# A change to a kernel

A Trainium2 kernel in raw Bass for eight cores. Each change is traced through the code before it is run; then its result is given, and at the end why.

## The inputs

From the reference program:

~~~python
kernel_name = 'mk_hybrid_d1_jaxref_1024_0c121e'
~~~

The reference program's inputs, by name, type and shape, before any split over the cores:

~~~text
L0_attn_a_x: float32 [8, 4096, 1024]
L0_attn_a_Wq: float32 [2048, 1024]
L0_attn_a_Wkv_down: float32 [64, 1024]
L0_attn_a_Wk_up: float32 [2048, 64]
L0_attn_a_Wv_up: float32 [2048, 64]
L0_attn_a_Wo: float32 [1024, 2048]
L0_attn_b_W_A: float32 [1024, 1024]
L0_attn_b_W_B: float32 [1024, 1024]
L0_attn_b_W_C: float32 [1024, 1024]
L0_ffn_signatures_raw: float32 [64, 1024]
L0_ffn_knot_values: float32 [8]
L0_ffn_temperature: float32 [1]
L0_ffn_compress_w1: float32 [1024, 256]
L0_ffn_compress_b1: float32 [256]
L0_ffn_compress_w2: float32 [256, 2]
L0_ffn_compress_b2: float32 [2]
L0_ffn_spline_w1: float32 [64, 2, 16]
L0_ffn_spline_b1: float32 [64, 16]
L0_ffn_spline_w2: float32 [64, 16, 1]
L0_ffn_spline_b2: float32 [64, 1]
L0_ffn_directions: float32 [64, 1024]
L0_ffn_norm_gamma: float32 [1024]
L0_ffn_norm_beta: float32 [1024]
L0_ffn_output_scale: float32 [1]
~~~

## The kernel

This version passes the check below. Parts that the changes do not touch are left out, as marked.

~~~python
import numpy as np
from contextlib import ExitStack
import concourse.bass as bass
import concourse.mybir as mybir
from concourse.bass_utils import run_bass_kernel_spmd
F32 = mybir.dt.float32
BF16 = mybir.dt.bfloat16
AF = mybir.ActivationFunctionType
ALU = mybir.AluOpType
AX = mybir.AxisListType
T = 4096
D = 1024
# ... lines 13 to 26 left out
def build_nc():
    nc = bass.Bass("TRN2", target_bir_lowering=False)
    I = {}
    def inp(name, shape, dt=F32):
        I[name] = nc.dram_tensor(name, shape, dt, kind="ExternalInput").ap()
# ... lines 32 to 44 left out
    xout = nc.dram_tensor("xout", [T, D], F32, kind="ExternalOutput").ap()
    xres = nc.dram_tensor("xres", [T, D], F32, kind="Internal").ap()
# ... lines 47 to 53 left out
    with ExitStack() as stack:
# ... lines 55 to 58 left out
        idn_b = sbt("idn_b", [128, 128], BF16)
# ... lines 60 to 81 left out
        mhalfv = sbt("mhalfv", [128, 2])
# ... lines 83 to 92 left out
        s1A, ssA, m2A, veA, rsA, nbA = [sbt(f"lnA{i}", [128, 2]) for i in range(6)]
        s1B, ssB, m2B, veB, rsB, muB = [sbt(f"lnB{i}", [128, 2]) for i in range(6)]
        s1C, ssC, m2C, veC, rsC, nbC = [sbt(f"lnC{i}", [128, 2]) for i in range(6)]
        cps = sbt("cps", [128, 4])
        cpt = sbt("cpt", [128, 4])
# ... lines 98 to 109 left out
        ohT = sbt("ohT", [64, 256], BF16)
        hm1 = sbt("hm1", [128, 32])
        hm2 = sbt("hm2", [128, 32])
        mgs = sbt("mgs", [128, 4])
        mag = sbt("mag", [128, 2])
        BIG1 = sbt("BIG1", [128, 32768], BF16)
        BIG2 = sbt("BIG2", [128, 32768], BF16)
        WA = sbt("WA", [128, 16384], BF16)
        SCR = sbt("SCR", [128, 6144])
        SCB = sbt("SCB", [128, 8192], BF16)
        psA = pst("psA", [128, 2048])
        psB = pst("psB", [128, 2048])
        psA_b = psA.bitcast(BF16)
        psB_b = psB.bitcast(BF16)
        S = {n: stack.enter_context(nc.semaphore(n)) for n in SEMS}
# ... lines 125 to 228 left out
        OTp = BIG2[:, 4 * T:8 * T]
# ... lines 230 to 577 left out
        def pe_item(t, x, q):
# ... lines 579 to 607 left out
            else:
# ... lines 609 to 614 left out
                if r < 16:
                    hh, mc = divmod(r, 8)
# ... lines 617 to 721 left out
        def dve_item(v, x):
# ... lines 723 to 726 left out
            elif kind == "s":
# ... lines 728 to 731 left out
                if h:
                    v.wait_ge(S["fb_v"], x + 1)
                    v.scalar_tensor_tensor(JK[jn(a) % 2], VB, 1.0, VB, ALU.mult, ALU.mult,
                                           accum_out=spv[:, w:w + 1]).then_inc(S["sp_j"], 1)
# ... lines 736 to 740 left out
            else:
# ... lines 742 to 744 left out
                if r < 16:
                    hh, mc = divmod(r, 8)
                    dst = lev_out(l)[1][:, mc * 1024 + hh * 512:mc * 1024 + (hh + 1) * 512]
# ... lines 748 to 757 left out
        def dve_spec_dot(v, i, c):
# ... lines 759 to 761 left out
            v.scalar_tensor_tensor(JK[q % 2], WSP[w][:, c * 1024:(c + 1) * 1024], 1.0, VB, ALU.mult, ALU.mult,
                                   accum_out=uf[w][:, c:c + 1]).then_inc(S["sp_j"], 1)
        def dve_spec_u(v, i):
# ... lines 765 to 771 left out
            else:
                v.wait_ge(S[f"sp_u{w}"], NIT - 1)
                ubv = ub[w].rearrange("p (c m) -> p c m", c=8)[:, :, 0]
                v.scalar_tensor_tensor(uf[w][:, 0:8], ubv, 1.0, ubv, ALU.mult, ALU.mult,
                                       accum_out=spv[:, 4 + w:5 + w]).then_inc(S["sp_uu"], 1)
# ... lines 777 to 821 left out
        NG = 16
# ... lines 823 to 828 left out
        scs = SCBf[:, 3592:3736]
# ... lines 830 to 839 left out
        hsb = [WA[:, 11264:13312], WA[:, 13312:15360]]
# ... lines 841 to 845 left out
        R_c = SCR.bitcast(BF16)[:, 0:8192]
# ... lines 847 to 852 stand in the diff
        MI_b = psB_b[:, 0:1024]
# ... lines 854 to 856 left out
        def rs_tile(q, t):
            z = (2 * q + t) % SLOTS
            return SCR[:, z * 1024:(z + 1) * 1024]
# ... lines 860 to 866 left out
        def xnt(q, t):
            o = (2 * q + t) % 4 * 1024
            return XNB[:, o:o + 1024]
        def tr_bank(app, g, t, third):
            return TB[t]
        def sp_tail(y, app):
            src, dst = (I["x"], xres) if app == 0 else (xres, xout)
# ... lines 874 to 881 left out
            def store(g):
                q = app * NG + g
                for t in range(2):
                    y.wait_ge(S["z_v"], 4 * q + 2 * t + 2)
                    y.dma_start(out=dst[g * 256 + t * 128:g * 256 + (t + 1) * 128, :], in_=rs_tile(q, t)
                                ).then_inc(rs_sem(q, t, "st"), 16)
            if app == 0:
                y.wait_ge(S["pw_st"], 80)
                y.wait_ge(S["fb_p"], XU_LAST + 1)
# ... lines 891 to 897 stand in the diff
                if app == 0 and g == 2:
# ... lines 899 to 904 left out
        def pe_scores(t, app, g):
            q = app * NG + g
            if g == 0:
                t.wait_ge(S["cw_ld"], 16)
# ... lines 909 to 914 stand in the diff
                                   sigsT[:, fc * 72:(fc + 1) * 72], start=(fc == 0), stop=(fc == 7))
            ins.then_inc(S["sc_p"], 1)
# ... lines 917 to 924 stand in the diff
                                   xnT[:, fc * 256:(fc + 1) * 256], start=(fc == 0), stop=(fc == 7))
            ins.then_inc(S["cw_p"], 1)
# ... lines 927 to 933 stand in the diff
                                   cw2_b[:, 2 * mc:2 * mc + 2], start=(mc == 0), stop=(mc == 1))
            ins.then_inc(S["cp_p"], 1)
# ... lines 936 to 942 stand in the diff
        def pe_spl(t, app, g):
# ... lines 944 to 950 left out
            for a in range(2):
                ins = t.matmul(MI[:, 148 + a:149 + a], ohT[0:64, a * 128:(a + 1) * 128], spl_b[0:64, 64:65],
                               start=True, stop=True)
            ins.then_inc(S["pm_p"], 1)
# ... lines 955 to 971 stand in the diff
                    t.wait_ge(S["t3_a"], 2 * (g - 2) + a + 1)
                elif app == 1 and g == 0:
                    t.wait_ge(S["t3_a"], 2 * NG)
                if q:
                    t.wait_ge(S["tr_a"], 2 * (q - 1) + a + 1)
                for fc in range(8):
                    ins = t.transpose(TB[a][:, fc * 128:(fc + 1) * 128], xnt(q, a)[:, fc * 128:(fc + 1) * 128], idn_b[:])
                ins.then_inc(S["tr_p"], 1)
# ... lines 980 to 988 left out
        SQ_AT = square_places()
        def act_sq(s, kind, q, a, src, acc):
            n = SQ_AT[kind, q, a]
            if n:
                s.wait_ge(S["sq_a"], n)
            s.activation(JKT, src, AF.Square, accum_out=acc[:, a:a + 1]).then_inc(S["sq_a"], 1)
        def act_sq_x2(s, app, g, a):
            q = app * NG + g
            s.wait_ge(S["x2_v"], 2 * q + a + 1)
            act_sq(s, "a", q, a, rs_tile(q, a), ssA)
        def act_sq_y(s, app, g, a):
            q = app * NG + g
            s.wait_ge(S["y_v"], 2 * q + a + 1)
            act_sq(s, "b", q, a, xnt(q, a), ssB)
        def act_sq_x3(s, g, a):
            s.wait_ge(S["z_v"], 4 * g + 2 * a + 2)
            act_sq(s, "c", g, a, rs_tile(g, a), ssC)
        def act_gelu(s, app, g):
            q = app * NG + g
            s.wait_ge(S["cw_p"], q + 1)
            if q:
                s.wait_ge(S["cp_p"], q)
            for mc in range(2):
                s.activation(hge[:, mc * 256:(mc + 1) * 256], CWB[:, mc * 256:(mc + 1) * 256], AF.Gelu,
# ... lines 1013 to 1022 stand in the diff
        def act_tanh_c(s, app, g):
            q = app * NG + g
            s.wait_ge(S["cp_v"], q + 1)
            if q:
                s.wait_ge(S["m_v"], 8 * q)
            s.activation(cpt[:], cps[:], AF.Tanh).then_inc(S["tc_a"], 1)
        def act_apply_a(s, app, g):
            q = app * NG + g
# ... lines 1031 to 1037 stand in the diff
                             bias=nbA[:, a:a + 1]).then_inc(S["la_a"], 1)
        def act_tr2(s, app, g):
            q = app * NG + g
            if q:
                s.wait_ge(S["sc_p"], q)
                s.wait_ge(S["cw_p"], q)
# ... lines 1044 to 1052 stand in the diff
                g.wait_ge(S["la_a"], 2 * q + a + 1)
                g.dma_start(out=rs_tile(q, a), in_=I["bet"], accum_op=ALU.add).then_inc(rs_sem(q, a, "be"), 16)
        def dve_ln(v, sem, n, s1, ss, m2, ve):
            v.tensor_tensor(m2[:], s1[:], s1[:], ALU.mult).then_inc(S[sem], 1)
            v.wait_ge(S[sem], n + 1)
            v.scalar_tensor_tensor(ve[:], ss[:], float(D), m2[:], ALU.mult, ALU.subtract).then_inc(S[sem], 1)
            v.wait_ge(S[sem], n + 2)
            v.tensor_scalar(ve[:], ve[:], 1.0 / (D * D), 1e-5, ALU.mult, ALU.add).then_inc(S[sem], 1)
        def dve_x2(v, app, g, a):
            q = app * NG + g
            v.wait_ge(rs_sem(q, a, "ld"), rs_cnt(q, a))
            v.wait_ge(S["wo_p"], 2 * q + a + 1)
# ... lines 1065 to 1071 stand in the diff
            v.wait_ge(S["sq_a"], SQ_AT["a", q, 1] + 1)
            v.wait_ge(S["x2_v"], 2 * q + 2)
            if q:
                v.wait_ge(S["la_a"], 2 * q)
            dve_ln(v, "la_v", 4 * q, s1A, ssA, m2A, veA)
        def dve_nba(v, app, g):
# ... lines 1078 to 1089 stand in the diff
            if q:
                v.wait_ge(S["tc_a"], q)
            v.tensor_tensor(cps[:], MI[:, 144:148], cb2_t[:], ALU.add).then_inc(S["cp_v"], 1)
        RT = 20
        def dve_calib(v, n, src, dst):
            rv = S["rt_v"]
            u = pcs.rearrange("p (s j) -> p s j", j=8)
            v.scalar_tensor_tensor(u, src.unsqueeze(2).to_broadcast([128, 16, 8]), 3.5,
                                   cj_t[:].unsqueeze(1).to_broadcast([128, 16, 8]), ALU.mult, ALU.add).then_inc(rv, 1)
            v.wait_ge(rv, n + 1)
            v.tensor_scalar(pcs[:], pcs[:], 0.0, 1.0, ALU.max, ALU.min).then_inc(rv, 1)
            v.wait_ge(rv, n + 2)
            v.tensor_tensor(u, u, dkn[:].unsqueeze(1).to_broadcast([128, 16, 8]), ALU.mult).then_inc(rv, 1)
            v.wait_ge(rv, n + 3)
            v.reduce_sum(dst, u, axis=AX.X).then_inc(rv, 1)
        def dve_first(v, n, src, dst):
            rv = S["rt_v"]
# ... lines 1107 to 1109 left out
            v.wait_ge(rv, n)
# ... lines 1111 to 1118 left out
            v.tensor_tensor(d3, e3, mxs[:, 2:4].unsqueeze(2).to_broadcast([128, 2, 8]), ALU.is_ge).then_inc(rv, 1)
        def dve_route0(v, app, g):
            q = app * NG + g
            v.wait_ge(S["th_a"], q + 1)
            if q:
                v.wait_ge(S["rt_v"], RT * q)
                v.wait_ge(S["oo_v"], q)
            dve_calib(v, RT * q, tcc[:], gts[:])
        def dve_route1(v, app, g):
            dve_first(v, RT * (app * NG + g) + 4, gts, ohc)
        def dve_route2(v, app, g):
            q = app * NG + g
            rv = S["rt_v"]
            n = RT * q
            th3 = thr.rearrange("p (a s) -> p a s", a=2)
            v.wait_ge(rv, n + 9)
            for a in range(2):
                o4 = ohc[:, a * 8:(a + 1) * 8].unsqueeze(2).to_broadcast([128, 8, 8])
                ins = v.tensor_tensor(prd[:, a * 64:(a + 1) * 64].rearrange("p (c l) -> p c l", c=8),
                                      th3[:, a, :].rearrange("p (c l) -> p c l", c=8), o4, ALU.mult)
            ins.then_inc(rv, 1)
# ... lines 1140 to 1149 stand in the diff
                v.wait_ge(S["oh_p"], q)
            for a in range(2):
                ins = v.tensor_tensor(oh_b[:, a * 64:(a + 1) * 64].rearrange("p (c l) -> p c l", c=8),
                                      ohc[:, a * 8:(a + 1) * 8].unsqueeze(2).to_broadcast([128, 8, 8]),
                                      ohl[:, a * 8:(a + 1) * 8].unsqueeze(1).to_broadcast([128, 8, 8]), ALU.mult)
            ins.then_inc(S["oo_v"], 1)
        def dve_oht(v, app, g):
            q = app * NG + g
            v.wait_ge(S["oh_p"], q + 1)
            if q:
                v.wait_ge(S["di_p"], 2 * q)
            v.tensor_copy(ohT[0:64, :], MI_b[0:64, 512:768]).then_inc(S["oh_v"], 1)
        def dve_mag(v, app, g):
            q = app * NG + g
# ... lines 1164 to 1186 stand in the diff
            v.tensor_scalar(mag[:], mgs[:, 2:4], oscb[:], None, ALU.mult).then_inc(mv, 1)
        def dve_y(v, app, g, a):
            q = app * NG + g
# ... lines 1190 to 1236 stand in the diff
            o = (mc % 2) * 256
            return t.matmul(SB[mc // 2 % 2][:, o:o + 256], idn_b[:], bblk(i)[:, mc * 256:(mc + 1) * 256],
                            start=True, stop=last)
# ... lines 1240 to 1247 stand in the diff
                t.wait_ge(S["p1_a"], 4 * i + u - 1)
            for m in range(2):
                mc = 2 * u + m
                ins = pe_add_b(t, i, mc, i == 0)
# ... lines 1252 to 1257 left out
        def act_p1(s, i, u):
            dst = H0.rearrange("p (f n) -> p f n", n=257)[:, 2 * u:2 * u + 2, 1:257] if i == NG - 1 else \
                hbuf[i % 2][:, u * 512:(u + 1) * 512].rearrange("p (f n) -> p f n", f=2)
            s.wait_ge(S["p1_p"], 4 * i + u + 1)
            s.activation(dst, SB[u % 2].rearrange("p (f n) -> p f n", f=2), AF.Identity,
                         scale=isig[:, 0:1]).then_inc(S["p1_a"], 1)
        def pe_xb(t, g, u):
            if g == 0 and u == 0:
                t.wait_ge(S["wb_ld"], 16)
                t.wait_ge(S["sg_v"], 4)
            if u == 0:
                t.wait_ge(S["t3_a"], 2 * g + 2)
            if u < 2 and g:
                t.wait_ge(S["p1_a"], 4 * (g - 1) + u + 3)
            if u >= 2:
                t.wait_ge(S["xb_a"], 4 * g + u - 1)
            for m in range(2):
                mc = 2 * u + m
                for kc in range(8):
                    ins = t.matmul(SB[u % 2][:, m * 256:(m + 1) * 256], WBT[:, kc * 1024 + mc * 128:kc * 1024 + (mc + 1) * 128],
# ... lines 1278 to 1283 stand in the diff
                for fc in range(8):
                    ins = t.transpose(TB[a][:, fc * 128:(fc + 1) * 128],
                                      X3N[:, a * 1024 + fc * 128:a * 1024 + (fc + 1) * 128], idn_b[:])
                ins.then_inc(S["t3_p"], 1)
        def ok(g):
            return 0 <= g < NG
        def pe_tail0(t):
            pe_sigma_c(t)
# ... lines 1292 to 1330 stand in the diff
                s.wait_ge(S["t3_p"], 2 * g)
            for a in range(2):
                s.activation(X3N[:, a * 1024:(a + 1) * 1024], rs_tile(g, a), AF.Identity, scale=rsC[:, a:a + 1],
                             bias=nbC[:, a:a + 1]).then_inc(S["lc_a"], 1)
        def act_tr3(s, g):
            if g:
                s.wait_ge(S["xb_p"], 4 * g)
            for a in range(2):
                s.wait_ge(S["t3_p"], 2 * g + a + 1)
                s.copy(f8(xn3T)[:, :, a * 128:(a + 1) * 128], f8(TB[a])).then_inc(S["t3_a"], 1)
        def act_xb(s, g, u):
            if g == 0 and u == 0:
                s.wait_ge(S["isq_v"], 4)
            if g == 12 and u == 0:
                s.wait_ge(S["wo_p"], 2 * 8)
            s.wait_ge(S["xb_p"], 4 * g + u + 1)
            s.activation(bblk(g)[:, u * 512:(u + 1) * 512], SB[u % 2], AF.Identity,
                         scale=sba).then_inc(S["xb_a"], 1)
        def act_tail0(s):
# ... lines 1350 to 1364 stand in the diff
                if ok(k + 1):
                    act_sq_x2(s, 0, k + 1, 0)
# ... lines 1367 to 1394 stand in the diff
            if g:
                v.wait_ge(S["lc_a"], 2 * g)
            dve_ln(v, "lc_v", 4 * g, s1C, ssC, m2C, veC)
        def dve_nbc(v, g):
            v.wait_ge(S["lc_g"], g + 1)
            v.scalar_tensor_tensor(nbC[:], s1C[:], -1.0 / D, rsC[:], ALU.mult, ALU.mult).then_inc(S["lc_v"], 1)
        def dve_tail0(v):
# ... lines 1402 to 1404 left out
            for k in range(-1, NG + 2):
# ... lines 1406 to 1416 stand in the diff
                if ok(k + 1):
# ... lines 1418 to 1442 stand in the diff
        def pool_tail0(g):
            g.wait_ge(S["at_pv"], NST * NKT)
            g.dma_start(out=cw1_b, in_=I["cw1"]).then_inc(S["cw_ld"], 16)
            g.dma_start(out=f8(ATr), in_=dram8(I["waT"])).then_inc(S["ar_ld"], 16)
# ... lines 1447 to 1456 stand in the diff
        Hv = [H0.rearrange("p (f n) -> p f n", n=257), H1.rearrange("p (f n) -> p f n", n=257)]
        KSW = [R_a, R_b, R_c, R_a]
        def pool_chunk(g):
# ... lines 1460 to 1467 left out
            g.wait_ge(S["z_v"], 4 * NG)
# ... lines 1469 to 1477 stand in the diff
                d = 1 << s
                ps = psA if s % 2 == 0 else psB
                t.wait_ge(S[f"ks_ld{s}"], 16)
                if s == 0:
                    t.wait_ge(S["p1_a"], 4 * NG)
                    t.wait_ge(S["y_v"], 2 * NG)
                    t.wait_ge(S["tr_a"], 2 * NG)
# ... lines 1485 to 1511 stand in the diff
                ps = psA if s % 2 == 0 else psB
                p8 = ps.rearrange("p (f n) -> p f n", f=8)
                src, dst = Hv[s % 2], Hv[(s + 1) % 2]
                if s:
                    v.wait_ge(S["ks_v"], 5 * s)
                else:
                    v.wait_ge(S["p1_a"], 4 * NG)
# ... lines 1519 to 1538 stand in the diff
            if u >= 2:
                t.wait_ge(S["st_a"], 4 * i + u - 1)
            for m in range(2):
                mc = 2 * u + m
# ... lines 1543 to 1548 left out
        def act_step(s, i, u):
            s.wait_ge(S["st_p"], 4 * i + u + 1)
            if u == 0 and i >= 2:
                s.wait_ge(S["wo_p"], 2 * (NG + i - 2) + 2)
            s.activation(hsb[i % 2][:, u * 512:(u + 1) * 512], SB[u % 2], AF.Identity,
                         scale=isig[:, 0:1]).then_inc(S["st_a"], 1)
        def pe_ys(t, g, a):
            q = NG + g
            if a == 0:
# ... lines 1558 to 1666 stand in the diff
        def _(t):
# ... lines 1668 to 1755 left out
~~~

## The check

Each version is built for the chip and then run in the instruction-level simulator with its race detector on. The run must end, and the outputs must be finite and agree with the reference within bounds. A version can fail by a data race, a semaphore race, a deadlock, NaN or inf, wrong values, a read of memory that it has not written, or a refusal by the build. The simulator fills memory that was never written with NaN and refuses most reads of bytes that still belong to an earlier tile. The race detector takes semaphore waits and drains, with what follows from them, as order. Queue order serves between TensorE's matmuls and transposes, except in the row-tile case below; on another engine it does not order a compute instruction's write after an earlier compute instruction's read, whatever the distance. It also counts as data races, when nothing orders them, two engines on one PSUM bank and 32-partition quadrant, reads included; two matmuls from different row tiles of one tiling mode into one bank and quadrant; and two Pool instructions in which different Q7 cores both read or both write the same 16 partitions, the cores being counted from each operand's start partition. A wait on an engine's compute instruction covers its earlier compute instructions. Most reads of SBUF or PSUM bytes last written under another tensor's name are refused, padding included.

## Change 1, to the kernel above

~~~diff
--- before.py
+++ after.py
@@ -847,6 +847,8 @@
         R_d = WA[:, 0:8192]
         CT = R_b
         Y = psA[:, 0:1024]
+        Y2 = psA[:, 1024:2048]
+        YT = [Y, Y2]
         TB = [psA_b[:, 2048:3072], psB_b[:, 1024:2048]]
         CWB = psA[:, 1536:2048]
         MI = psB[:, 0:512]
@@ -891,7 +893,7 @@
                 y.dma_start(out=gam_t, in_=I["gam"]).then_inc(S["gb_ld"], 16)
             else:
                 y.wait_ge(S["lc_a"], 2 * NG)
-                y.wait_ge(S["ks_p"], 3)
+                y.wait_ge(S["ks_p"], 12)
                 for z in range(SLOTS):
                     y.wait_ge(S[f"rs_st{z}"], 16 * len(range(z, 2 * NG, SLOTS)))
             for g in range(3):
@@ -909,6 +911,7 @@
             t.wait_ge(S["tr_a"], 2 * q + 2)
             if q:
                 t.wait_ge(S["m_v"], 8 * q)
+                t.wait_ge(S["th_a"], q)
             for a in range(2):
                 for fc in range(8):
                     ins = t.matmul(MI[:, a * 72:(a + 1) * 72], xnT[:, fc * 256 + a * 128:fc * 256 + (a + 1) * 128],
@@ -917,8 +920,10 @@
         def pe_cw(t, app, g):
             q = app * NG + g
             t.wait_ge(S["tr_a"], 2 * q + 2)
-            if q:
-                t.wait_ge(S["ge_a"], 2 * q)
+            if g + 1 < NG:
+                t.wait_ge(S["x2_v"], 2 * q + 4)
+            else:
+                t.wait_ge(S["y_v"], 2 * q)
             for mc in range(2):
                 for fc in range(8):
                     ins = t.matmul(CWB[:, mc * 256:(mc + 1) * 256], cw1_b[:, fc * 256 + mc * 128:fc * 256 + (mc + 1) * 128],
@@ -927,7 +932,8 @@
         def pe_comp(t, app, g):
             q = app * NG + g
             t.wait_ge(S["ge_a"], 2 * q + 2)
-            t.wait_ge(S["sc_v"], q + 1)
+            if q:
+                t.wait_ge(S["cp_v"], q)
             for a in range(2):
                 for mc in range(2):
                     ins = t.matmul(MI[:, 144 + 2 * a:146 + 2 * a], hge[:, mc * 256 + a * 128:mc * 256 + (a + 1) * 128],
@@ -936,7 +942,6 @@
         def pe_oht(t, app, g):
             q = app * NG + g
             t.wait_ge(S["oo_v"], q + 1)
-            t.wait_ge(S["cp_v"], q + 1)
             for a in range(2):
                 ins = t.transpose(MI_b[0:64, 512 + a * 128:512 + (a + 1) * 128], oh_b[:, a * 64:(a + 1) * 64], idn_b[:])
             ins.then_inc(S["oh_p"], 1)
@@ -955,17 +960,23 @@
         def pe_dirs(t, app, g, a):
             q = app * NG + g
             if a:
-                t.wait_ge(S["y_v"], 2 * q + 1)
+                t.wait_ge(S["ge_a"], 2 * q + 2)
+                if g + 1 < NG:
+                    t.wait_ge(S["tr_a"], 2 * q + 3)
+                else:
+                    t.wait_ge(S["t3_a"], 2 * (NG - 1))
             elif g + 1 < NG:
-                t.wait_ge(S["x2_v"], 2 * q + 4)
+                t.wait_ge(S["x2_v"], 2 * q + 3)
             else:
                 t.wait_ge(S["y_v"], 2 * q)
             for n in range(2):
-                ins = t.matmul(Y[:, n * 512:(n + 1) * 512], ohT[0:64, a * 128:(a + 1) * 128],
+                ins = t.matmul(YT[a][:, n * 512:(n + 1) * 512], ohT[0:64, a * 128:(a + 1) * 128],
                                dirs_b[:, n * 512:(n + 1) * 512], start=True, stop=True)
             ins.then_inc(S["di_p"], 1)
         def pe_tr2(t, app, g):
             q = app * NG + g
+            if g >= 2:
+                t.wait_ge(S["y_v"], 2 * (q - 2) + 2)
             for a in range(2):
                 t.wait_ge(S["la_a"], 2 * q + a + 1)
                 if app == 0 and g >= 2:
@@ -1013,10 +1024,10 @@
                              bias=cb1_c[:, mc:mc + 1]).then_inc(S["ge_a"], 1)
         def act_tanh_s(s, app, g):
             q = app * NG + g
-            s.wait_ge(S["sc_v"], q + 1)
+            s.wait_ge(S["sc_p"], q + 1)
             if q:
                 s.wait_ge(S["rt_v"], RT * q)
-            sc3 = scs.rearrange("p (a s) -> p a s", a=2)
+            sc3 = MI[:, 0:144].rearrange("p (a s) -> p a s", a=2)
             s.activation(tcc.rearrange("p (a l) -> p a l", a=2), sc3[:, :, 64:72], AF.Tanh, scale=thsc[:])
             s.activation(thr.rearrange("p (a s) -> p a s", a=2), sc3[:, :, 0:64], AF.Tanh,
                          scale=thsc[:]).then_inc(S["th_a"], 1)
@@ -1031,7 +1042,7 @@
             s.wait_ge(S["la_v"], 4 * q + 4)
             for a in range(2):
                 if app == 1 and g == 0:
-                    s.wait_ge(S["sq_p"], NSEQ)
+                    s.wait_ge(S["sq_p"], 2 * NSEQ)
                 if 2 * q + a >= 4:
                     s.wait_ge(S["z_v"], 4 * (q - 2) + 2 * a + 1)
                 s.activation(xnt(q, a), rs_tile(q, a), AF.Identity, scale=rsA[:, a:a + 1],
@@ -1044,9 +1055,9 @@
             for a in range(2):
                 s.wait_ge(S["tr_p"], 2 * q + a + 1)
                 s.copy(f8(xnT)[:, :, a * 128:(a + 1) * 128], f8(TB[a])).then_inc(S["tr_a"], 1)
-        def pool_pow(g, sem_in, n, dst, src, sem_out):
+        def pool_rstd(g, sem_in, n, dst, src, w, sem_out):
             g.wait_ge(S[sem_in], n)
-            g.tensor_tensor(dst[:], src[:], mhalfv[:, 0:2], ALU.pow).then_inc(S[sem_out], 1)
+            g.tensor_tensor(dst, src, mhalfv[:, 0:w], ALU.pow).then_inc(S[sem_out], 1)
         def pool_beta(g, app, gg):
             q = app * NG + gg
             for a in range(2):
@@ -1065,7 +1076,7 @@
             if q and a == 0:
                 v.wait_ge(S["la_v"], 4 * q)
             scale = 1.0 if app == 0 else isig[:, 2:3]
-            v.scalar_tensor_tensor(rs_tile(q, a), Y, scale, rs_tile(q, a), ALU.mult, ALU.add,
+            v.scalar_tensor_tensor(rs_tile(q, a), YT[a], scale, rs_tile(q, a), ALU.mult, ALU.add,
                                    accum_out=s1A[:, a:a + 1]).then_inc(S["x2_v"], 1)
         def dve_lna(v, app, g):
             q = app * NG + g
@@ -1078,12 +1089,6 @@
             q = app * NG + g
             v.wait_ge(S["la_g"], q + 1)
             v.scalar_tensor_tensor(nbA[:], s1A[:], -1.0 / D, rsA[:], ALU.mult, ALU.mult).then_inc(S["la_v"], 1)
-        def dve_sc(v, app, g):
-            q = app * NG + g
-            v.wait_ge(S["sc_p"], q + 1)
-            if q:
-                v.wait_ge(S["th_a"], q)
-            v.tensor_copy(scs, MI[:, 0:144]).then_inc(S["sc_v"], 1)
         def dve_cp(v, app, g):
             q = app * NG + g
             v.wait_ge(S["cp_p"], q + 1)
@@ -1140,10 +1145,14 @@
             v.wait_ge(rv, n + 10)
             v.reduce_sum(tcl.rearrange("p (a l) -> p a l", a=2),
                          prd.rearrange("p (a c l) -> p a l c", a=2, c=8), axis=AX.X).then_inc(rv, 1)
-            v.wait_ge(rv, n + 11)
+        def dve_route3(v, app, g):
+            n = RT * (app * NG + g)
+            v.wait_ge(S["rt_v"], n + 11)
             dve_calib(v, n + 11, tcl[:], gts[:])
+        def dve_route4(v, app, g):
+            n = RT * (app * NG + g)
             dve_first(v, n + 15, gts, ohl)
-            v.wait_ge(rv, n + 20)
+            v.wait_ge(S["rt_v"], n + 20)
         def dve_onehot(v, app, g):
             q = app * NG + g
             if q:
@@ -1164,23 +1173,24 @@
             mv = S["m_v"]
             n = 8 * q
             pr = MI[:, 384:512].rearrange("p (a s) -> p a s", a=2)
-            c3 = cpt.rearrange("p (a i) -> p a i", a=2)
-            h1 = hm1.rearrange("p (a s) -> p a s", a=2)
-            h2 = hm2.rearrange("p (a s) -> p a s", a=2)
             v.wait_ge(S["pm_p"], q + 1)
             v.wait_ge(S["tc_a"], q + 1)
             if q:
                 v.wait_ge(S["y_v"], 2 * q)
+            h1 = hm1.rearrange("p (a s) -> p a s", a=2)
+            h2 = hm2.rearrange("p (a s) -> p a s", a=2)
+            c3 = cpt.rearrange("p (a i) -> p a i", a=2)
             v.tensor_tensor(h1, pr[:, :, 0:16], c3[:, :, 0:1].to_broadcast([128, 2, 16]), ALU.mult).then_inc(mv, 1)
-            v.tensor_tensor(h2, pr[:, :, 16:32], c3[:, :, 1:2].to_broadcast([128, 2, 16]), ALU.mult).then_inc(mv, 1)
-            v.wait_ge(mv, n + 2)
-            v.tensor_tensor(hm1[:], hm1[:], hm2[:], ALU.add).then_inc(mv, 1)
+            v.wait_ge(mv, n + 1)
+            for a in range(2):
+                v.scalar_tensor_tensor(h2[:, a, :], pr[:, a, 16:32], cpt[:, 2 * a + 1:2 * a + 2], h1[:, a, :],
+                                       ALU.mult, ALU.add).then_inc(mv, 1)
             v.wait_ge(mv, n + 3)
-            v.tensor_tensor(h1, h1, pr[:, :, 32:48], ALU.add).then_inc(mv, 1)
+            v.tensor_tensor(h1, h2, pr[:, :, 32:48], ALU.add).then_inc(mv, 1)
             v.wait_ge(mv, n + 4)
-            v.scalar_tensor_tensor(h2, h1, 0.0, pr[:, :, 48:64], ALU.max, ALU.mult).then_inc(mv, 1)
-            v.wait_ge(mv, n + 5)
-            v.reduce_sum(mgs[:, 0:2], h2, axis=AX.X).then_inc(mv, 1)
+            for a in range(2):
+                v.scalar_tensor_tensor(h2[:, a, :], h1[:, a, :], 0.0, pr[:, a, 48:64],
+                                       ALU.max, ALU.mult, accum_out=mgs[:, a:a + 1]).then_inc(mv, 1)
             v.wait_ge(mv, n + 6)
             v.tensor_tensor(mgs[:, 2:4], mgs[:, 0:2], MI[:, 148:150], ALU.add).then_inc(mv, 1)
             v.wait_ge(mv, n + 7)
@@ -1190,47 +1200,51 @@
             if a == 0:
                 v.wait_ge(S["m_v"], 8 * (q + 1))
                 if q:
-                    v.wait_ge(S["lb_v"], 4 * q)
+                    v.wait_ge(S["lb_v"], 8 * q)
             v.wait_ge(S["di_p"], 2 * q + a + 1)
             v.wait_ge(S["tr_p"], 2 * q + a + 1)
-            v.scalar_tensor_tensor(xnt(q, a), Y, mag[:, a:a + 1], xnt(q, a), ALU.mult, ALU.add,
+            v.scalar_tensor_tensor(xnt(q, a), YT[a], mag[:, a:a + 1], xnt(q, a), ALU.mult, ALU.add,
                                    accum_out=s1B[:, a:a + 1]).then_inc(S["y_v"], 1)
-        def dve_lnb(v, app, g):
-            q = app * NG + g
-            v.wait_ge(S["sq_a"], SQ_AT["b", q, 1] + 1)
-            v.wait_ge(S["y_v"], 2 * q + 2)
+        def dve_lnb(v, app, g, a):
+            q = app * NG + g
+            n = 8 * q + 4 * a
+            bv = S["lb_v"]
+            s1, ss, m2, ve, mu = (x[:, a:a + 1] for x in (s1B, ssB, m2B, veB, muB))
+            v.wait_ge(S["sq_a"], SQ_AT["b", q, a] + 1)
+            v.wait_ge(S["y_v"], 2 * q + a + 1)
             if q:
-                v.wait_ge(S["z_v"], 4 * q)
-            dve_ln(v, "lb_v", 4 * q, s1B, ssB, m2B, veB)
-            v.tensor_scalar(muB[:], s1B[:], 1.0 / D, None, ALU.mult).then_inc(S["lb_v"], 1)
+                v.wait_ge(S["z_v"], 4 * q - 2 + 2 * a)
+            v.tensor_tensor(m2, s1, s1, ALU.mult).then_inc(bv, 1)
+            v.tensor_scalar(mu, s1, 1.0 / D, None, ALU.mult).then_inc(bv, 1)
+            v.wait_ge(bv, n + 1)
+            v.scalar_tensor_tensor(ve, ss, float(D), m2, ALU.mult, ALU.subtract).then_inc(bv, 1)
+            v.wait_ge(bv, n + 3)
+            v.tensor_scalar(ve, ve, 1.0 / (D * D), 1e-5, ALU.mult, ALU.add).then_inc(bv, 1)
         def dve_z0(v, app, g, a):
             q = app * NG + g
-            if a == 0:
-                v.wait_ge(S["lb_v"], 4 * q + 4)
-                if app == 0 and g:
-                    v.wait_ge(S["lc_v"], 4 * g)
+            v.wait_ge(S["lb_v"], 8 * q + 4 * a + 2)
+            if a == 0 and app == 0 and g:
+                v.wait_ge(S["lc_v"], 4 * g)
             v.wait_ge(S["z_v"], 4 * q + 2 * a)
             v.scalar_tensor_tensor(tz, xnt(q, a), muB[:, a:a + 1], gam_t, ALU.subtract, ALU.mult).then_inc(S["z_v"], 1)
         def dve_z1(v, app, g, a):
             q = app * NG + g
             v.wait_ge(S["z_v"], 4 * q + 2 * a + 1)
-            v.wait_ge(S["lb_g"], q + 1)
+            v.wait_ge(S["lb_g"], 2 * q + a + 1)
             v.wait_ge(rs_sem(q, a, "be"), rs_cnt(q, a))
             v.scalar_tensor_tensor(rs_tile(q, a), tz, rsB[:, a:a + 1], rs_tile(q, a), ALU.mult, ALU.add,
                                    accum_out=s1C[:, a:a + 1]).then_inc(S["z_v"], 1)
         def pe_wo(t, g, a):
             if g % 2 == 0 and a == 0:
                 t.wait_ge(S["at_ov"], NOV * (2 * g + 4))
-            if a:
-                t.wait_ge(S["x2_v"], 2 * g + 1)
-            elif g >= 2:
-                t.wait_ge(S["y_v"], 2 * (g - 2) + 2)
+            if g >= 2:
+                t.wait_ge(S["y_v"], 2 * (g - 2) + 1 + a)
             elif g == 1:
-                t.wait_ge(S["x2_v"], 2)
+                t.wait_ge(S["x2_v"], 1 + a)
             for hp in range(4):
                 o = (g // 2 * 4 + hp) * 512 + (g % 2) * 256 + a * 128
                 for n in range(2):
-                    ins = t.matmul(Y[:, n * 512:(n + 1) * 512], OTp[:, o:o + 128],
+                    ins = t.matmul(YT[a][:, n * 512:(n + 1) * 512], OTp[:, o:o + 128],
                                    WVO[:, hp * 1024 + n * 512:hp * 1024 + (n + 1) * 512], start=(hp == 0), stop=(hp == 3))
             ins.then_inc(S["wo_p"], 1)
         def pe_add_b(t, i, mc, last):
@@ -1240,8 +1254,9 @@
         def pe_p1(t, i, u):
             if i == 1 and u == 0:
                 t.wait_ge(S["ar_ld"], 16)
+            if u < 2:
+                t.wait_ge(S["xb_a"], 4 * i + 3 + u)
             if u == 0:
-                t.wait_ge(S["xb_a"], 4 * (i + 1))
                 if i:
                     t.wait_ge(S["p1_a"], 4 * i)
             if u >= 2:
@@ -1278,6 +1293,8 @@
                                    xn3T[:, kc * 256:(kc + 1) * 256], start=(kc == 0), stop=(kc == 7))
             ins.then_inc(S["xb_p"], 1)
         def pe_tr3(t, g):
+            t.wait_ge(S["x2_v"], 2 * min(g + 2, NG - 1) + 2)
+            t.wait_ge(S["y_v"], 2 * g + 2)
             for a in range(2):
                 t.wait_ge(S["lc_a"], 2 * g + a + 1)
                 t.wait_ge(S["tr_a"], 2 * min(g + 1, NG - 1) + a + 1)
@@ -1292,39 +1309,34 @@
             for k in range(-1, NG + 2):
                 if ok(k):
                     pe_scores(t, 0, k)
-                if ok(k + 1):
-                    pe_wo(t, k + 1, 0)
                 if ok(k - 2):
                     pe_p1(t, k - 2, 0)
                     pe_p1(t, k - 2, 1)
+                if ok(k + 1):
+                    pe_wo(t, k + 1, 0)
+                    pe_wo(t, k + 1, 1)
+                if ok(k - 2):
                     pe_p1(t, k - 2, 2)
+                    pe_p1(t, k - 2, 3)
+                if ok(k - 1):
+                    pe_tr3(t, k - 1)
                 if ok(k):
                     pe_cw(t, 0, k)
-                if ok(k + 1):
-                    pe_wo(t, k + 1, 1)
-                if ok(k - 1):
-                    pe_tr3(t, k - 1)
-                if ok(k - 2):
-                    pe_p1(t, k - 2, 3)
                 if ok(k - 1):
                     pe_xb(t, k - 1, 0)
+                    pe_xb(t, k - 1, 1)
+                    pe_xb(t, k - 1, 2)
+                if ok(k):
+                    pe_oht(t, 0, k)
+                if ok(k + 1):
+                    pe_tr2(t, 0, k + 1)
                 if ok(k):
                     pe_comp(t, 0, k)
-                    pe_oht(t, 0, k)
-                if ok(k - 1):
-                    pe_xb(t, k - 1, 1)
-                if ok(k):
                     pe_spl(t, 0, k)
-                if ok(k - 1):
-                    pe_xb(t, k - 1, 2)
-                if ok(k + 1):
-                    pe_tr2(t, 0, k + 1)
-                if ok(k):
                     pe_dirs(t, 0, k, 0)
+                    pe_dirs(t, 0, k, 1)
                 if ok(k - 1):
                     pe_xb(t, k - 1, 3)
-                if ok(k):
-                    pe_dirs(t, 0, k, 1)
         def act_apply_c(s, g):
             s.wait_ge(S["lc_v"], 4 * g + 4)
             if g:
@@ -1350,15 +1362,17 @@
             s.wait_ge(S["fb_p"], XU_LAST + 1)
             s.wait_ge(S["pw_st"], 80)
             for k in range(-1, NG + 2):
+                if ok(k - 1):
+                    act_sq_y(s, 0, k - 1, 0)
                 if ok(k):
                     act_tanh_s(s, 0, k)
+                if ok(k - 1):
+                    act_sq_y(s, 0, k - 1, 1)
                 if ok(k - 2):
                     act_p1(s, k - 2, 0)
+                    act_p1(s, k - 2, 1)
                 if ok(k - 1):
                     act_sq_x3(s, k - 1, 0)
-                if ok(k - 2):
-                    act_p1(s, k - 2, 1)
-                if ok(k - 1):
                     act_sq_x3(s, k - 1, 1)
                 if ok(k - 2):
                     act_p1(s, k - 2, 2)
@@ -1367,28 +1381,25 @@
                 if ok(k - 1):
                     act_apply_c(s, k - 1)
                     act_tr3(s, k - 1)
-                if ok(k):
-                    act_gelu(s, 0, k)
-                if ok(k + 1):
-                    act_sq_x2(s, 0, k + 1, 1)
                 if ok(k - 2):
                     act_p1(s, k - 2, 3)
+                if ok(k + 1):
+                    act_sq_x2(s, 0, k + 1, 1)
+                if ok(k):
+                    act_gelu(s, 0, k)
                 if ok(k - 1):
                     act_xb(s, k - 1, 0)
+                    act_xb(s, k - 1, 1)
+                if ok(k + 1):
+                    act_apply_a(s, 0, k + 1)
+                if ok(k - 1):
+                    act_xb(s, k - 1, 2)
+                if ok(k + 1):
+                    act_tr2(s, 0, k + 1)
                 if ok(k):
                     act_tanh_c(s, 0, k)
-                if ok(k + 1):
-                    act_apply_a(s, 0, k + 1)
-                if ok(k - 1):
-                    act_xb(s, k - 1, 1)
-                    act_xb(s, k - 1, 2)
-                if ok(k + 1):
-                    act_tr2(s, 0, k + 1)
                 if ok(k - 1):
                     act_xb(s, k - 1, 3)
-                if ok(k):
-                    act_sq_y(s, 0, k, 0)
-                    act_sq_y(s, 0, k, 1)
         def dve_lnc(v, g):
             v.wait_ge(S["sq_a"], SQ_AT["c", g, 1] + 1)
             v.wait_ge(S["z_v"], 4 * g + 4)
@@ -1406,11 +1417,10 @@
                 if k == 0:
                     for j in range(10):
                         dve_norm(v, NST - 1, j)
-                if ok(k):
-                    dve_sc(v, 0, k)
-                if ok(k - 1):
-                    dve_lnb(v, 0, k - 1)
+                if ok(k - 1):
+                    dve_lnb(v, 0, k - 1, 0)
                     dve_z0(v, 0, k - 1, 0)
+                    dve_lnb(v, 0, k - 1, 1)
                     dve_z1(v, 0, k - 1, 0)
                     dve_z0(v, 0, k - 1, 1)
                     dve_z1(v, 0, k - 1, 1)
@@ -1418,25 +1428,22 @@
                     dve_x2(v, 0, k + 1, 0)
                 if ok(k - 1):
                     dve_lnc(v, k - 1)
+                    dve_nbc(v, k - 1)
+                if ok(k + 1):
+                    dve_x2(v, 0, k + 1, 1)
                 if ok(k):
                     dve_route0(v, 0, k)
-                if ok(k - 1):
-                    dve_nbc(v, k - 1)
-                if ok(k):
                     dve_route1(v, 0, k)
-                if ok(k + 1):
-                    dve_x2(v, 0, k + 1, 1)
-                if ok(k):
                     dve_route2(v, 0, k)
+                if ok(k + 1):
+                    dve_lna(v, 0, k + 1)
+                    dve_nba(v, 0, k + 1)
+                if ok(k):
+                    dve_route3(v, 0, k)
+                    dve_route4(v, 0, k)
                     dve_onehot(v, 0, k)
-                if ok(k + 1):
-                    dve_lna(v, 0, k + 1)
-                if ok(k):
+                    dve_oht(v, 0, k)
                     dve_cp(v, 0, k)
-                    dve_oht(v, 0, k)
-                if ok(k + 1):
-                    dve_nba(v, 0, k + 1)
-                if ok(k):
                     dve_mag(v, 0, k)
                     dve_y(v, 0, k, 0)
                     dve_y(v, 0, k, 1)
@@ -1447,10 +1454,11 @@
             pool_sigma_c(g)
             for k in range(-1, NG + 2):
                 if ok(k - 1):
-                    pool_pow(g, "lb_v", 4 * (k - 1) + 3, rsB, veB, "lb_g")
-                    pool_pow(g, "lc_v", 4 * (k - 1) + 3, rsC, veC, "lc_g")
-                if ok(k + 1):
-                    pool_pow(g, "la_v", 4 * (k + 1) + 3, rsA, veA, "la_g")
+                    pool_rstd(g, "lb_v", 8 * (k - 1) + 4, rsB[:, 0:1], veB[:, 0:1], 1, "lb_g")
+                    pool_rstd(g, "lb_v", 8 * (k - 1) + 8, rsB[:, 1:2], veB[:, 1:2], 1, "lb_g")
+                    pool_rstd(g, "lc_v", 4 * (k - 1) + 3, rsC[:], veC[:], 2, "lc_g")
+                if ok(k + 1):
+                    pool_rstd(g, "la_v", 4 * (k + 1) + 3, rsA[:], veA[:], 2, "la_g")
                     pool_beta(g, 0, k + 1)
         KSP = 4
         NSEQ = 15
@@ -1469,9 +1477,9 @@
             g.wait_ge(S["t3_p"], 2 * NG)
             g.dma_start(out=f8(R_d), in_=dram8(m256_d)).then_inc(S["ks_ld4"], 16)
             g.memset(Hv[0][:, :, 0:1], 0.0).then_inc(S["h0_g"], 1)
-            g.wait_ge(S["ks_p"], 1)
+            g.wait_ge(S["ks_p"], 4)
             g.dma_start(out=f8(R_a), in_=dram8(m128_d)).then_inc(S["ks_ld3"], 16)
-            g.wait_ge(S["ks_p"], 2)
+            g.wait_ge(S["ks_p"], 8)
             g.dma_start(out=f8(CT), in_=dram8(I["wcT"])).then_inc(S["ct_ld"], 16)
         def pe_chunk(t):
             for s in range(KSP):
@@ -1485,27 +1493,32 @@
                     t.wait_ge(S["t3_a"], 2 * NG)
                     t.wait_ge(S["ge_a"], 2 * NG)
                     t.wait_ge(S["xb_a"], 4 * NG)
-                else:
-                    t.wait_ge(S["ks_v"], 5 * s)
                 if s == 1:
                     t.wait_ge(S["m_v"], 8 * NG)
                 for mc in range(8):
                     for kc in range(8):
+                        if s and mc == 0 and kc % 2 == 0:
+                            t.wait_ge(S["ks_v"], 5 * s - 3 + kc // 2)
                         ins = t.matmul(ps[:, mc * 256:mc * 256 + 256 - d], KSW[s][:, kc * 1024 + mc * 128:kc * 1024 + (mc + 1) * 128],
                                        Hv[s % 2][:, kc, 1:257 - d], start=(kc == 0), stop=(kc == 7))
-                ins.then_inc(S["ks_p"], 1)
+                    if mc % 2:
+                        ins.then_inc(S["ks_p"], 1)
             t.wait_ge(S["ks_ld4"], 16)
             for j in range(1, NSEQ + 1):
-                if j == 1:
-                    t.wait_ge(S["ks_v"], 5 * KSP)
-                else:
-                    t.wait_ge(S["sq_v"], j - 1)
-                for mc in range(8):
-                    for kc in range(8):
-                        ins = t.matmul(psA[:, (j % 2) * 512 + mc * 16:(j % 2) * 512 + (mc + 1) * 16],
-                                       R_d[:, kc * 1024 + mc * 128:kc * 1024 + (mc + 1) * 128],
-                                       Hv[0][:, kc, 1 + 16 * (j - 1):1 + 16 * j], start=(kc == 0), stop=(kc == 7))
-                ins.then_inc(S["sq_p"], 1)
+                for mh, kh in ((0, 0), (1, 0), (0, 1), (1, 1)):
+                    if mh == 0:
+                        if j == 1:
+                            t.wait_ge(S["ks_v"], 5 * KSP - 2 + 2 * kh)
+                        else:
+                            t.wait_ge(S["sq_v"], 2 * (j - 1) - 1 + kh)
+                    o = (j % 2) * 1024 + mh * 512
+                    for mc in range(4):
+                        for kc in range(4 * kh, 4 * kh + 4):
+                            ins = t.matmul(psA[:, o + mc * 16:o + (mc + 1) * 16],
+                                           R_d[:, kc * 1024 + (4 * mh + mc) * 128:kc * 1024 + (4 * mh + mc + 1) * 128],
+                                           Hv[0][:, kc, 1 + 16 * (j - 1):1 + 16 * j], start=(mc == 0 and kc == 0), stop=(kc == 7))
+                    if kh:
+                        ins.then_inc(S["sq_p"], 1)
         def dve_chunk(v):
             for s in range(KSP):
                 d = 1 << s
@@ -1519,20 +1532,22 @@
                     v.wait_ge(S["xb_p"], 4 * NG)
                     v.wait_ge(S["z_v"], 4 * NG)
                 v.tensor_copy(dst[:, :, 1:1 + d], src[:, :, 1:1 + d]).then_inc(S["ks_v"], 1)
-                v.wait_ge(S["ks_p"], s + 1)
                 for c in range(4):
+                    v.wait_ge(S["ks_p"], 4 * s + c + 1)
                     v.tensor_tensor(dst[:, 2 * c:2 * c + 2, 1 + d:257], p8[:, 2 * c:2 * c + 2, 0:256 - d],
                                     src[:, 2 * c:2 * c + 2, 1 + d:257], ALU.add).then_inc(S["ks_v"], 1)
             for j in range(1, NSEQ + 1):
-                v.wait_ge(S["sq_p"], j)
                 if j == 1:
                     v.wait_ge(S["ks_v"], 5 * KSP)
-                hv = Hv[0][:, :, 1 + 16 * j:1 + 16 * (j + 1)]
-                v.tensor_tensor(hv, psA[:, (j % 2) * 512:(j % 2) * 512 + 128].rearrange("p (f n) -> p f n", f=8), hv,
-                                ALU.add).then_inc(S["sq_v"], 1)
+                for mh in range(2):
+                    o = (j % 2) * 1024 + mh * 512
+                    hv = Hv[0][:, 4 * mh:4 * mh + 4, 1 + 16 * j:1 + 16 * (j + 1)]
+                    v.wait_ge(S["sq_p"], 2 * j - 1 + mh)
+                    v.tensor_tensor(hv, psA[:, o:o + 64].rearrange("p (f n) -> p f n", f=4), hv,
+                                    ALU.add).then_inc(S["sq_v"], 1)
         def pe_step(t, i, u):
             if i == 0 and u == 0:
-                t.wait_ge(S["sq_v"], NSEQ)
+                t.wait_ge(S["sq_v"], 2 * NSEQ)
                 t.wait_ge(S["h0_g"], 1)
             if u == 0 and i:
                 t.wait_ge(S["st_a"], 4 * i)
@@ -1558,109 +1573,107 @@
                 t.wait_ge(S["st_a"], 4 * g + 4)
                 if g == 0:
                     t.wait_ge(S["ct_ld"], 16)
-            if a:
-                t.wait_ge(S["x2_v"], 2 * q + 1)
-            elif g >= 2:
-                t.wait_ge(S["y_v"], 2 * (q - 2) + 2)
+            if g >= 2:
+                t.wait_ge(S["y_v"], 2 * (q - 2) + 1 + a)
             elif g == 1:
-                t.wait_ge(S["x2_v"], 2 * q)
+                t.wait_ge(S["x2_v"], 2 * q - 1 + a)
             for n in range(2):
                 for kc in range(8):
-                    ins = t.matmul(Y[:, n * 512:(n + 1) * 512], hsb[g % 2][:, kc * 256 + a * 128:kc * 256 + (a + 1) * 128],
+                    ins = t.matmul(YT[a][:, n * 512:(n + 1) * 512], hsb[g % 2][:, kc * 256 + a * 128:kc * 256 + (a + 1) * 128],
                                    CT[:, kc * 1024 + n * 512:kc * 1024 + (n + 1) * 512], start=(kc == 0), stop=(kc == 7))
             ins.then_inc(S["wo_p"], 1)
         def pe_tail1(t):
             for k in range(-2, NG + 1):
                 if ok(k):
                     pe_scores(t, 1, k)
-                if ok(k + 1):
-                    pe_ys(t, k + 1, 0)
                 if ok(k + 2):
                     pe_step(t, k + 2, 0)
-                if ok(k + 1):
+                    pe_step(t, k + 2, 1)
+                if ok(k + 1):
+                    pe_ys(t, k + 1, 0)
                     pe_ys(t, k + 1, 1)
+                if ok(k + 2):
+                    pe_step(t, k + 2, 2)
                 if ok(k):
                     pe_cw(t, 1, k)
                 if ok(k + 2):
-                    pe_step(t, k + 2, 1)
-                    pe_step(t, k + 2, 2)
+                    pe_step(t, k + 2, 3)
+                if ok(k):
+                    pe_oht(t, 1, k)
+                if ok(k + 1):
+                    pe_tr2(t, 1, k + 1)
                 if ok(k):
                     pe_comp(t, 1, k)
-                    pe_oht(t, 1, k)
-                if ok(k + 2):
-                    pe_step(t, k + 2, 3)
-                if ok(k):
                     pe_spl(t, 1, k)
-                if ok(k + 1):
-                    pe_tr2(t, 1, k + 1)
-                if ok(k):
                     pe_dirs(t, 1, k, 0)
                     pe_dirs(t, 1, k, 1)
         def act_tail1(s):
             for k in range(-2, NG + 1):
                 if ok(k):
                     act_tanh_s(s, 1, k)
+                if ok(k - 1):
+                    act_sq_y(s, 1, k - 1, 0)
+                    act_sq_y(s, 1, k - 1, 1)
                 if ok(k + 2):
                     act_step(s, k + 2, 0)
+                    act_step(s, k + 2, 1)
                 if ok(k + 1):
                     act_sq_x2(s, 1, k + 1, 0)
+                if ok(k + 2):
+                    act_step(s, k + 2, 2)
+                if ok(k + 1):
                     act_sq_x2(s, 1, k + 1, 1)
                 if ok(k):
                     act_gelu(s, 1, k)
                 if ok(k + 2):
-                    act_step(s, k + 2, 1)
-                    act_step(s, k + 2, 2)
+                    act_step(s, k + 2, 3)
+                if ok(k + 1):
+                    act_apply_a(s, 1, k + 1)
+                    act_tr2(s, 1, k + 1)
                 if ok(k):
                     act_tanh_c(s, 1, k)
-                if ok(k + 1):
-                    act_apply_a(s, 1, k + 1)
-                if ok(k + 2):
-                    act_step(s, k + 2, 3)
-                if ok(k + 1):
-                    act_tr2(s, 1, k + 1)
-                if ok(k):
-                    act_sq_y(s, 1, k, 0)
-                    act_sq_y(s, 1, k, 1)
         def dve_tail1(v):
             for k in range(-2, NG + 1):
                 if ok(k):
-                    dve_sc(v, 1, k)
-                if ok(k - 1):
-                    dve_lnb(v, 1, k - 1)
+                    dve_route0(v, 1, k)
+                if ok(k - 1):
+                    dve_lnb(v, 1, k - 1, 0)
                     dve_z0(v, 1, k - 1, 0)
+                if ok(k):
+                    dve_route1(v, 1, k)
+                if ok(k + 1):
+                    dve_x2(v, 1, k + 1, 0)
+                if ok(k - 1):
                     dve_z1(v, 1, k - 1, 0)
-                if ok(k + 1):
-                    dve_x2(v, 1, k + 1, 0)
-                if ok(k):
-                    dve_route0(v, 1, k)
-                    dve_route1(v, 1, k)
+                    dve_lnb(v, 1, k - 1, 1)
                 if ok(k + 1):
                     dve_x2(v, 1, k + 1, 1)
+                if ok(k - 1):
+                    dve_z0(v, 1, k - 1, 1)
                 if ok(k):
                     dve_route2(v, 1, k)
+                if ok(k + 1):
+                    dve_lna(v, 1, k + 1)
+                    dve_nba(v, 1, k + 1)
+                if ok(k):
+                    dve_route3(v, 1, k)
+                    dve_route4(v, 1, k)
                     dve_onehot(v, 1, k)
-                if ok(k + 1):
-                    dve_lna(v, 1, k + 1)
+                    dve_oht(v, 1, k)
+                if ok(k - 1):
+                    dve_z1(v, 1, k - 1, 1)
                 if ok(k):
                     dve_cp(v, 1, k)
-                if ok(k - 1):
-                    dve_z0(v, 1, k - 1, 1)
-                if ok(k):
-                    dve_oht(v, 1, k)
-                if ok(k + 1):
-                    dve_nba(v, 1, k + 1)
-                if ok(k - 1):
-                    dve_z1(v, 1, k - 1, 1)
-                if ok(k):
                     dve_mag(v, 1, k)
                     dve_y(v, 1, k, 0)
                     dve_y(v, 1, k, 1)
         def pool_tail1(g):
             for k in range(-2, NG + 1):
                 if ok(k - 1):
-                    pool_pow(g, "lb_v", 4 * (NG + k - 1) + 3, rsB, veB, "lb_g")
-                if ok(k + 1):
-                    pool_pow(g, "la_v", 4 * (NG + k + 1) + 3, rsA, veA, "la_g")
+                    pool_rstd(g, "lb_v", 8 * (NG + k - 1) + 4, rsB[:, 0:1], veB[:, 0:1], 1, "lb_g")
+                    pool_rstd(g, "lb_v", 8 * (NG + k - 1) + 8, rsB[:, 1:2], veB[:, 1:2], 1, "lb_g")
+                if ok(k + 1):
+                    pool_rstd(g, "la_v", 4 * (NG + k + 1) + 3, rsA[:], veA[:], 2, "la_g")
                     pool_beta(g, 1, k + 1)
         block = stack.enter_context(nc.Block())
         @block.tensor
~~~

### Trace

1. Hunks in order.
 - Views: adds `Y2 = psA[:, 1024:2048]` and `YT`.
 - sp_tail: `ks_p` wait 3 becomes 12.
 - pe_scores adds `th_a >= q`. pe_cw swaps its `ge_a` wait for `x2_v`/`y_v`. pe_comp drops `sc_v` and gains `cp_v >= q`. pe_oht drops `cp_v >= q+1`.
 - pe_dirs: `YT[a]` with new waits. pe_tr2 gains `y_v`.
 - act_tanh_s reads `MI[:, 0:144]` directly. dve_sc is gone.
 - pool_rstd: width argument. Routes 3 and 4 are split. dve_mag has its sums fused. dve_lnb runs per half with 8 `lb_v` counts per q.
 - pe_wo and pe_ys use `YT[a]`. pe_p1 has split `xb_a` waits. pe_tr3 gains `x2_v` and `y_v`.
 - Queue orders of tails 0 and 1 change on every engine. `ks_p` counts by 4 and `sq_p`/`sq_v` by 2 per trip.

2. Bank map, at 512 fp32 per bank. psA: Y = A0, A1; Y2 = A2, A3; `TB[0] = psA_b[:, 2048:3072]` is fp32 1024..1535 = A2; CWB = A3. psB: MI and MI_b = B0; TB[1] = B1. Y2 therefore shares banks with TB[0] and CWB, and B0 holds scores (0:144), comp (144:148), one-hot transposes (256:384) and the spl outputs (148:150, 384:512).

3. Does the new Y2 collide with A2/A3 users? Middle trip, app 0, k=5.
 - wo(6,1) waits `y_v >= 2*4+2 = 10`, so y(4,1) has read Y2. dirs(4,1) had already waited `ge_a >= 10` and `tr_a >= 11`, covering gelu(4) and the copy of TB[0] for 5.
 - tr3(4) waits `x2_v >= 14`, which is x2(6,1), and `y_v >= 10`. cw(5) waits `x2_v >= 14`. tr2(6) follows tr3(4) and waits `t3_a >= 9`, the copy of TB[0].
 - dirs(5,1) waits `ge_a >= 12` and `tr_a >= 13`, the copy of TB[0] for 6.
 - Last trip: dirs(15,1) waits `t3_a >= 30`, tr3(14)'s copies; tr3(15) waits `y_v >= 32`. These waits close steady-state Y2.
 - First trip: wo(0,1) now writes A2/A3 with no wait of its own, behind the wait inside wo(0,0). Whether attention still has a reader there is in left-out lines, so it stays undecided.

4. Do the new PE/ACT/DVE orders deadlock? At k=5 DVE needs sq_y(4,0) before lnb(4,0), and ACT issues it first. tanh_s(5) needs scores(5), whose needs are `tr_a >= 12`, `m_v >= 40`, `th_a >= 5`, all from the trip before. tr3(4) waits for x2(6,1), which comes after nbc(4); that needs sq_x3(4) and p1(3,0..1), issued ahead. oht(5) needs onehot(5), behind nba(6), behind sq_x2(6,1), which precedes gelu(5) on ACT. tanh_c(5) needs cp(5), then comp(5), then gelu(5), all earlier on ACT. No cycle shows.

5. Does the moved act_sq_y break `SQ_AT`? The old order of squares is y(k-1) pair, x3(k-1) pair, x2(k+1) pair; the new order is the same, since sq_y(k-1) heads trip k. In app 1 it is y(k-1), x2(k+1) both ways. The count sequence is unchanged.

6. dve_lnb counts: `bv` rises by m2, mu, ve, ve = 4 per half. m2 is awaited at n+1 and the first ve at n+3. z0 waits 8q+4a+2, which includes mu. pool_rstd waits 8q+4 and 8q+8. dve_y waits 8q. The totals agree. dve_mag makes 1+2+1+2+1+1 = 8 `m_v` counts, matching `8*(q+1)`.

7. Chunk counts: `ks_p` is 4 per stage. The DVE waits `4*s+c+1`, and pool waits 4 and 8 mean stages 0 and 1. In the seq loop, `start=(mc == 0 and kc == 0)` clears the bank once; on the chip the other columns then overwrite on clear bits and later kc add, as the Trainium skill's PSUM page describes (its `has_written` rule). Each mh has its own bank. j alternates A2/A3 and A0/A1. The `sq_v` waits `2(j-1)-1+kh` precede both halves.

8. Bank B0 gets a full walk, because comp and oht have traded places. Previously comp waited `sc_v`, oht waited `cp_v >= q+1`, so each reader was finished before the next write. New PE order within trip k: scores, ..., oht, tr2(k+1), comp, spl. DVE order: onehot, oht copy, cp, mag.
 - scores(k) waits `m_v >= 8k` and `th_a >= k`, so the prior reads are over.
 - tanh_s(k) reads B0 on ACT. oht(k) waits `oo_v >= k+1`, and route0(k) waited `th_a >= k+1`, so that read is over.
 - oht(k) ends with `oh_p`. Then DVE runs `v.tensor_copy(ohT[0:64, :], MI_b[0:64, 512:768])`, reading B0 on partitions 0-63, and increments `oh_v`.
 - comp(k) writes `MI[:, 144 + 2 * a:146 + 2 * a]`, B0 on all 128 partitions. Its waits are `ge_a >= 2q+2` and `cp_v >= q`. Is any of these later than the copy?

9. Trace for k=0, q=0: comp(0) waits only `ge_a >= 2`. gelu(0) needs `cw_p >= 1`, and cw(0) stands before oht(0) on PE, so this says nothing about the copy. The only PE work between is tr2(1): `la_a >= 3, 4` and `tr_a >= 1, 2`. apply_a(1) needs `la_v >= 8`, from dve_nba(1), which stands before route3, route4, onehot and the oht copy on DVE. No edge reaches the copy.

10. Trace for k=5: comp(5) waits `ge_a >= 12` and `cp_v >= 5`, the latter being cp(4). tr2(6) adds `y_v >= 10`, `la_a >= 13, 14`, `t3_a >= 9, 10`, `tr_a >= 11, 12`. All these come before oht copy 5. For k=15 there is no tr2(16); comp(15) follows oht(15) directly on PE, gelu(15) long issuable. The copy starts when `oh_p` arrives, just as comp begins. App 1 has the same sequence at q=16..31.

11. Could a left-out line supply the edge? pe_comp, pe_tr2 and pe_oht are printed whole. Lines 944-950 belong to pe_spl, after comp, too late. Columns 144:148 and 256:384 are disjoint, yet the Trainium skill's PSUM page says two engines in one bank and quadrant collide even on disjoint columns, reads included. The suspicion stands.

12. A second pair: dve_cp(k) reads `MI[:, 144:148]` after `cp_p`, and spl(k) then writes B0. pe_oht's removed `cp_v >= q+1` used to stand before spl. Whether pe_spl's unseen lines wait on `cp_v` is not visible, so this is only likely.

13. Weighing: step 9's missing order exists on the very first group of app 0 and recurs every group; waits elsewhere balance and no hang appears. With the detector, the comp matmul against the DVE read of `MI_b` in B0 should be reported first. The forecast is a data race by PSUM bank conflict.

Verdict before the run: it fails with a data race (chance of passing: 5 in 100).

### Result

The version failed with a data race.

~~~text
PsumBankConflict: PSUM bank conflict (core 0): PE WRITE(psB) and the earlier DVE READ(psB) both use PSUM bank 4, partitions 0-31, and nothing orders them: the earlier instruction is DVE instruction #1128 and engine PE is only synchronized with DVE instructions through #1127.
Prior Instruction I-25370 : DVE TensorCopy out=[dt.bfloat16@ohT_set:[[256, 64], [1, 256]]] in=[dt.bfloat16@psB_set+512:[[4096, 64], [1, 256]]]  update:S[oh_v]++1
Current Instruction I-9782 :  PE Matmult out=[dt.float32@psB_set+144:[[2048, 128], [1, 2]]] in=[dt.bfloat16@cw2_b_set:[[4, 128], [1, 2]], dt.bfloat16@WA_set+15360:[[16384, 128], [1, 128]]] start_tensor_calc=True stop_tensor_calc=False tile_size=(128, 128) tile_position=(0, 0) 
~~~

## Why change 1 failed

Another version passed the same check. Against the failing version (the hunks that bear on the fault; 4 others are left out):

~~~diff
--- before.py
+++ after.py
@@ -932,8 +932,7 @@
         def pe_comp(t, app, g):
             q = app * NG + g
             t.wait_ge(S["ge_a"], 2 * q + 2)
-            if q:
-                t.wait_ge(S["cp_v"], q)
+            t.wait_ge(S["th_a"], q + 1)
             for a in range(2):
                 for mc in range(2):
                     ins = t.matmul(MI[:, 144 + 2 * a:146 + 2 * a], hge[:, mc * 256 + a * 128:mc * 256 + (a + 1) * 128],
@@ -942,6 +941,7 @@
         def pe_oht(t, app, g):
             q = app * NG + g
             t.wait_ge(S["oo_v"], q + 1)
+            t.wait_ge(S["cp_v"], q + 1)
             for a in range(2):
                 ins = t.transpose(MI_b[0:64, 512 + a * 128:512 + (a + 1) * 128], oh_b[:, a * 64:(a + 1) * 64], idn_b[:])
             ins.then_inc(S["oh_p"], 1)
@@ -1325,13 +1325,15 @@
                 if ok(k - 1):
                     pe_xb(t, k - 1, 0)
                     pe_xb(t, k - 1, 1)
+                if ok(k):
+                    pe_comp(t, 0, k)
+                if ok(k - 1):
                     pe_xb(t, k - 1, 2)
                 if ok(k):
                     pe_oht(t, 0, k)
                 if ok(k + 1):
                     pe_tr2(t, 0, k + 1)
                 if ok(k):
-                    pe_comp(t, 0, k)
                     pe_spl(t, 0, k)
                     pe_dirs(t, 0, k, 0)
                     pe_dirs(t, 0, k, 1)
@@ -1441,9 +1443,9 @@
                 if ok(k):
                     dve_route3(v, 0, k)
                     dve_route4(v, 0, k)
+                    dve_cp(v, 0, k)
                     dve_onehot(v, 0, k)
                     dve_oht(v, 0, k)
-                    dve_cp(v, 0, k)
                     dve_mag(v, 0, k)
                     dve_y(v, 0, k, 0)
                     dve_y(v, 0, k, 1)
@@ -1599,11 +1603,11 @@
                 if ok(k + 2):
                     pe_step(t, k + 2, 3)
                 if ok(k):
+                    pe_comp(t, 1, k)
                     pe_oht(t, 1, k)
                 if ok(k + 1):
                     pe_tr2(t, 1, k + 1)
                 if ok(k):
-                    pe_comp(t, 1, k)
                     pe_spl(t, 1, k)
                     pe_dirs(t, 1, k, 0)
                     pe_dirs(t, 1, k, 1)
@@ -1658,12 +1663,12 @@
                 if ok(k):
                     dve_route3(v, 1, k)
                     dve_route4(v, 1, k)
+                    dve_cp(v, 1, k)
                     dve_onehot(v, 1, k)
                     dve_oht(v, 1, k)
                 if ok(k - 1):
                     dve_z1(v, 1, k - 1, 1)
                 if ok(k):
-                    dve_cp(v, 1, k)
                     dve_mag(v, 1, k)
                     dve_y(v, 1, k, 0)
                     dve_y(v, 1, k, 1)
~~~

`pe_oht(k)` transposes into `MI_b[0:64, 512:768]` (fp32 columns 256 to 383 of psB's first bank), and DVE copies them out in `dve_oht`. Change 1 moved `pe_comp` behind `pe_oht` on PE. `pe_comp` then waits only `ge_a >= 2q+2` and `cp_v >= q`, that is gelu(q) and the previous group's `dve_cp`; neither follows the copy. The matmul into `MI[:, 144:148]` can therefore write that bank while DVE reads it. The message names this pair: TensorCopy #1128 and the Matmult at psB+144, PE being synchronized only through #1127, likely the onehot that `oo_v` announces. The columns are disjoint, but the rule, in the message and the Trainium skill's PSUM page, goes by bank and quadrant.

Before change 1, comp preceded oht on PE, and oht waited `cp_v >= q+1`. The repair restores that: `pe_comp` stands before `pe_oht`, which waits `cp_v` again. `dve_cp` moves ahead of `dve_oht`, since otherwise oht and cp would wait on each other. This cures the pair: comp can no longer run after its own group's oht. That spl waits for the copy rests on left-out lines.

On a chip the pair can overlap: the skill page reports a `PSUM_COLLISION` error and wrong reads.

The trace in hindsight. The forecast was right, and by the true cause. Steps 8 to 11 decided it: the traded places, the waits of `pe_comp` and `pe_tr2`, and the shared bank. The recounts hold: `ge_a >= 12`, `cp_v >= 5`, `la_a >= 13, 14`, `tr_a >= 11, 12` at k=5; `m_v` 8 and `lb_v` 8 per group. Two remarks are loose, without bearing on the verdict: step 1 says that queue orders change on every engine, but Pool only has its `lb` power split in two at the same place; and step 4's "all earlier on ACT" holds of gelu(5) alone, since cp(5) runs on DVE and comp(5) on PE.

Step 12's doubt (cp's read against spl's write) rested on left-out `pe_spl` lines. The failing run does not settle it; in the passing version `pe_oht` waits `cp_v >= q+1` before spl, so that pair is ordered there. Step 3's doubt about wo(0,1) rested on left-out attention lines; no printed hunk of the passing version touches `pe_wo`, but 4 hunks are left out, so its pass does not by itself settle the doubt.

To carry over. When a change reorders writers of one PSUM bank on TensorE, list for each moved write every read of that bank and quadrant still open on another engine, disjoint columns included, and check that one of its waits, or an earlier wait of TensorE, follows that read.
